# A change to a kernel

A Trainium2 kernel in raw Bass. Each change is traced through the code before it is run; then its result is given, and at the end why.

## The inputs

From the reference program:

~~~python
kernel_name = 'mk_sandwich_d2_jaxref_r8_b6bcf8'
~~~

The reference program's inputs, by name, type and shape:

~~~text
L0_attn_x: float32 [32, 256, 128]
L0_attn_W_q: float32 [64, 128]
L0_attn_W_k: float32 [64, 128]
L0_attn_W_v: float32 [1024, 128]
L0_attn_W_nudge: float32 [16, 4, 4]
L0_attn_chamber_bonus: float32 [16, 16]
L0_attn_W_out: float32 [128, 1024]
L0_attn_simple_roots: float32 [4, 4]
L0_ffn_w1_w: float32 [512, 128]
L0_ffn_w1_s: float32 [512]
L0_ffn_w2_w: float32 [512, 128]
L0_ffn_w2_s: float32 [512]
L0_ffn_h1_w: float32 [512, 512]
L0_ffn_h1_s: float32 [512]
L0_ffn_h2_w: float32 [512, 512]
L0_ffn_h2_s: float32 [512]
L0_ffn_w3_w: float32 [128, 512]
L0_ffn_w3_s: float32 [128]
L1_attn_Wi: float32 [128, 128]
L1_attn_bi: float32 [128]
L1_attn_Wh: float32 [128, 128]
L1_attn_bh: float32 [128]
L1_ffn_gate_w: float32 [128, 32]
L1_ffn_shared_gate_w: float32 [128, 256]
L1_ffn_shared_up_w: float32 [128, 256]
L1_ffn_shared_down_w: float32 [256, 128]
L1_ffn_routed_gate_w: float32 [32, 128, 256]
L1_ffn_routed_up_w: float32 [32, 128, 256]
L1_ffn_routed_down_w: float32 [32, 256, 128]
~~~

## The kernel

This version passes the check below. Parts that the changes do not touch are left out, as marked.

~~~python
from contextlib import ExitStack
import concourse.bass as bass
from concourse import mybir
F32 = mybir.dt.float32
F32R = mybir.dt.float32r
BF16 = mybir.dt.bfloat16
I32 = mybir.dt.int32
ALU = mybir.AluOpType
ACT = mybir.ActivationFunctionType
AX = mybir.AxisListType
P = 128
B, T, D = 32, 256, 128
HEADS, DH, DV = 16, 4, 64
TT = T // P
GH = 4
GROUPS = HEADS // GH
AUG = 32
# ... lines 18 to 21 left out
RING = 8
PAIRS_A = HEADS // 2
# ... lines 24 to 27 left out
CT = CHUNK // P
E = 32
# ... lines 30 to 35 left out
XS, SHARED, THIRD, ROW_ID, OWNER = 0, D, 2 * D, 3 * D, 3 * D + 1
# ... lines 37 to 40 left out
def wait(eng, sem, value):
    if isinstance(value, int) and value <= 0:
        return
    eng.wait_ge(sem, value)
# ... lines 45 to 49 left out
def clear(nc, sems):
    numbers = sorted(sem.num for sem in sems)
    with nc.Block(no_gpsimd_drain=True) as block:
        @block.gpsimd
        def _(pool):
            first = numbers[0]
            for here, following in zip(numbers, numbers[1:] + [None]):
                if following != here + 1:
                    pool.sem_clear(range(first, here + 1))
                    first = following
def mixing_weights(nc, ctx, early):
    def sb(name, shape, dt=F32):
        return ctx.enter_context(nc.sbuf_tensor(name, shape, dt))
# ... lines 63 to 73 left out
def attention_layer(nc, x, w_qk, w_v, w_rot, w_out, bonus0, bonus_step, x1_d, mix, mix_d, room, row_buf, sorted_d):
    with ExitStack() as ctx:
        def sb(name, shape, dt=F32):
            return ctx.enter_context(nc.sbuf_tensor(name, shape, dt))
# ... lines 78 to 84 left out
        wqk = sb("wqk", [P, 2 * HEADS * DH])
# ... lines 86 to 90 left out
        pick = sb("pick", [P, GROUPS, AUG])
# ... lines 92 to 99 left out
        xa = sb("xa", [P, TT, D])
        stat_a = sb("stat_a", [P, TT, 6])
        mv_ya = sb("mv_ya", [P, 2, TT, 2])
        ve_ya = sb("ve_ya", [P, 2, TT])
        rstd_ya = sb("rstd_ya", [P, 2, TT])
        xn = sb("xn", [P, TT, D])
        xnT = [sb(f"xnT{i}", [P, T]) for i in range(2)]
        sq1 = sb("sq1", [P, TT * 2 * HEADS, DH])
# ... lines 108 to 110 left out
        root_t = sb("root_t", [P, TT * 3 * HEADS])
        root_u = sb("root_u", [P, TT * 3 * HEADS])
        qkn = sb("qkn", [P, TT, 2 * HEADS, DH])
        qkT = sb("qkT", [P, T])
        sq2 = sb("sq2", [P, TT, HEADS, DH])
# ... lines 116 to 122 stand in the diff
        q5 = sb("q5", [P, TT, HEADS, DH + 1])
        k5_wide = sb("k5", [P, P + HEADS, DH + 1])
        k5 = k5_wide[:, 0:TT * HEADS, :].rearrange("p (i h) c -> p i h c", i=TT)
        rest = [sb(f"rest{i}", [P, TT * HEADS * (DH + 1)]) for i in range(4)]
        q_part = sb("q_part", [P, 3, TT * HEADS, DH + 1], BF16)
        k_part = sb("k_part", [P, 3, TT * HEADS, DH + 1], BF16)
        q_aug = sb("q_aug", [P, TT * HEADS, AUG], BF16)
# ... lines 130 to 136 stand in the diff
               for i in range(2)]
        views += 2 * SPAN
# ... lines 139 to 144 stand in the diff
        rec_mid = sb("rec_mid", [P, T], BF16)
        rec_parts = sb("rec_parts", [P, T], BF16)
        back_to_r = sb("back_to_r", [P, PAIRS_A, 2, DV], BF16)
        wv_part = [sb(f"wv_{i}", [P, HEADS * DV], F32R) for i in ("high", "low")]
        xnT_part = [[sb(f"xnT{k}_{i}", [P, T], F32R) for i in ("high", "low")] for k in range(2)]
# ... lines 150 to 158 left out
        outp = ps("outp", [P, 2, T])
        total = ps("total", [P, 512])
        spread = ps("spread", [P, 2, T])
        front = ps("front", [P, 512])
        turned = ps("turned", [P, 512])
# ... lines 164 to 172 stand in the diff
        STEPS_K = 5
# ... lines 174 to 180 stand in the diff
            def row(b):
                return [v if 0 <= v < B else None for v in (b, b + 1, b + 2, b + 3, b - 1, b - 2)] + [b % 2]
            for b in range(-3, 3):
                step(*row(b))
            with eng.Fori(0, (B - 6) // 2) as i:
# ... lines 186 to 191 left out
        def _(sp):
            def weights():
                for dst, src in ((wqk[:], w_qk), (wrot[:], w_rot), (wv[:], w_v),
                                 (bon0[:], bonus0.to_broadcast([P, HEADS, 8])),
                                 (bond[:], bonus_step.to_broadcast([P, HEADS, 8])),
                                 (wout[:], w_out.rearrange("(c p) d -> p c d", p=P))):
                    sp.dma_start(dst, src).then_inc(s["w"], 16)
# ... lines 199 to 209 left out
            def step(b, f, n, m, z, y, par):
# ... lines 211 to 217 left out
                if m is not None:
                    wait(sp, s["xn"], m)
                    sp.dma_start(xa[:], x[m].rearrange("(i p) d -> p i d", p=P) if isinstance(m, int)
                                 else x[bass.ds(m, 1)].rearrange("o (i p) d -> p (o i) d", p=P)).then_inc(s["xa"], 16)
                if isinstance(m, int) and m == 0:
                    weights()
# ... lines 224 to 236 left out
        def _(pool):
            def const(ins):
                const.n += 1
                ins.then_inc(s["const"], 1)
                pool.wait_ge(s["const"], const.n)
# ... lines 242 to 244 left out
                                     pattern=[[-1, P]], channel_multiplier=1))
            const(pool.memset(pow_half[:], -0.5))
            const(pool.tensor_copy(ident_b[:], ident[:]))
            def late_constants():
# ... lines 249 to 254 stand in the diff
                for row, fill, base in ((high_row, 1.0, 0), (mid_row, -1.0, -GROUPS), (low_row, -1.0, -2 * GROUPS)):
                    const(pool.memset(row[:], 0.0))
                    const(pool.affine_select(out=row[:].rearrange("p (g j) -> p g j", j=GH),
                                             in_=row[:].rearrange("p (g j) -> p g j", j=GH),
                                             compare_op=ALU.not_equal, fill=fill, base=base,
                                             pattern=[[-1, GROUPS], [-AUG, GH]], channel_multiplier=1))
                const(pool.memset(pick[:], 0.0))
                flat = pick[:].rearrange("p g c -> p (g c)")
                const(pool.memset(flat[:, 0:GROUPS * (AUG + 1) - AUG:AUG + 1], 1.0))
                for row in (GROUPS, 2 * GROUPS):
                    const(pool.memset(flat[:, row:row + GROUPS * (AUG + 1) - AUG:AUG + 1], 1.0))
                const(pool.memset(pick[:, :, 3 * GROUPS:], 1.0))
# ... lines 267 to 270 left out
                const(pool.tensor_tensor(bond[:], bond[:], bon0[:], ALU.subtract))
            def mask(b, p):
                if b is None:
                    return
                wait_apart(pool, s["prob"], HEADS * b + 2 * p + 2, s["const"])
                blocks = prob[:, p % (RING // 2), 0:2].rearrange("p c i q -> p (c i) q")
                pool.affine_select(out=blocks, in_=blocks, compare_op=ALU.is_ge, fill=0.0, base=0,
                                   pattern=[[0, 4], [1, P]], channel_multiplier=-1).then_inc(s["masked"], 1)
            def split(value, part, name, n):
# ... lines 280 to 282 left out
                for k in range(3):
                    pool.tensor_scalar(parts[k], v, 1.0, 0.0, ALU.mult, ALU.add).then_inc(s[name], 1)
                    c += 1
                    if k < 2:
                        wait_apart(pool, s[name], STEPS_K * n + c, s["const"])
                        pool.tensor_tensor(rest[k + (2 if name == "qsplit" else 0)][:], v, parts[k],
                                           ALU.subtract).then_inc(s[name], 1)
                        c += 1
                        wait_apart(pool, s[name], STEPS_K * n + c, s["const"])
                        v = rest[k + (2 if name == "qsplit" else 0)][:]
            def rstd(y, m):
# ... lines 294 to 299 left out
                pool.tensor_scalar(ve_ya[:, h], mv_ya[:, h, :, 1], 1.0, EPS, ALU.mult, ALU.add).then_inc(s["ve"], 1)
                wait_apart(pool, s["ve"], n + 1, s["const"])
                pool.tensor_tensor(rstd_ya[:, h], ve_ya[:, h], pow_half[:, h], ALU.pow).then_inc(s["rstd"], 1)
            def bonus(n, between):
                wait_apart(pool, s["sg"], n + 1, s["const"])
                wait_apart(pool, s["p_bonT"], n, s["const"])
                def did(ins):
                    did.c += 1
                    ins.then_inc(s["bon"], 1)
                    wait_apart(pool, s["bon"], BON * n + did.c, s["const"])
                did.c = 0
                def sig(r, w):
                    return sg[:, :, :, r:r + 1].to_broadcast([P, TT, HEADS, w])
# ... lines 313 to 317 left out
                for r in range(1, 4):
# ... lines 319 to 321 left out
                    sr = sg[:].rearrange("p i h r -> p (i h) r")[:, :, r:r + 1].to_broadcast([P, TT * HEADS, w])
                    did(pool.tensor_tensor(t, pair[:, :, :, 1], pair[:, :, :, 0], ALU.subtract))
                    did(pool.tensor_tensor(t, t, sr, ALU.mult))
                    out = bv[r][:].rearrange("p i h c -> p (i h) c") if r < 3 \
                        else k5_wide[:, 0:TT * HEADS, DH:DH + 1]
# ... lines 327 to 329 left out
            def split_weight(name, k):
# ... lines 331 to 334 left out
                pool.tensor_tensor(low, whole[name][:, k], high.bitcast(F32), ALU.subtract)\
# ... lines 336 to 351 left out
            def step(b, f, n, m, z, y, par):
                if isinstance(m, int) and m == 1:
                    late_constants()
                if f is not None:
                    wait_apart(pool, s["qkn"], f + 1, s["const"])
                    pool.tensor_scalar(k5[:, :, :, 0:DH], qkn[:, :, HEADS:, :], 1.0, 0.0,
                                       ALU.mult, ALU.add).then_inc(s["kcopy"], 1)
                    bonus(f, lambda p: mask(b, p))
                    mask(b, 3)
                    wait_apart(pool, s["kcopy"], f + 1, s["const"])
                    wait_apart(pool, s["p_kaT"], f, s["const"])
                    split(k5, k_part, "ksplit", f)
                    wait_apart(pool, s["ksplit"], STEPS_K * (f + 1), s["const"])
                    kp = k_part[:].rearrange("p k r c -> p r k c")
                    rows = k_aug[:].rearrange("p r (m c) -> p r m c", c=DH)
                    pool.tensor_scalar(rows[:, :, 0:3, :], kp[:, :, :, 0:DH], 1.0, 0.0, ALU.mult, ALU.add)
                    pool.tensor_scalar(rows[:, :, 3:5, :], kp[:, :, 0:2, 0:DH], 1.0, 0.0, ALU.mult, ALU.add)
                    pool.tensor_scalar(rows[:, :, 5, :], kp[:, :, 0, 0:DH], 1.0, 0.0, ALU.mult, ALU.add)
                    pool.tensor_scalar(k_aug[:, :, 27:30], kp[:, :, :, DH], 1.0, 0.0,
                                       ALU.mult, ALU.add).then_inc(s["kaug"], 1)
# ... lines 372 to 380 left out
                if f is not None:
                    wait_apart(pool, s["q5"], f + 1, s["const"])
                    wait_apart(pool, s["p_qaT"], f, s["const"])
                    split(q5[:], q_part, "qsplit", f)
                mask(b, 6)
                if f is not None:
                    wait_apart(pool, s["qsplit"], STEPS_K * (f + 1), s["const"])
                    qp = q_part[:].rearrange("p k r c -> p r k c")
                    rows = q_aug[:].rearrange("p r (m c) -> p r m c", c=DH)
                    for lo, hi, k in ((0, 3, 0), (3, 5, 1), (5, 6, 2)):
                        pool.tensor_scalar(rows[:, :, lo:hi, :],
                                           qp[:, :, k:k + 1, 0:DH].to_broadcast([P, TT * HEADS, hi - lo, DH]),
                                           1.0, 0.0, ALU.mult, ALU.add)
                    pool.tensor_scalar(q_aug[:, :, 24:27], qp[:, :, :, DH], 1.0, 0.0,
                                       ALU.mult, ALU.add).then_inc(s["qaug"], 1)
                if y is not None or m is not None:
                    rstd(y, m)
# ... lines 398 to 400 left out
        def _(pe):
            pe.wait_ge(s["const"], N_IDENT)
            def scores(b, par, p):
# ... lines 404 to 406 left out
                if p == 0:
                    wait(pe, s["qaT"], b + 1)
                    wait(pe, s["kaT"], b + 1)
                wait(pe, s["prob"], HEADS * b + 2 * p)
                for k in range(2):
                    for i in range(2):
                        j = 2 * (p % 2) + i
                        r = slice(AUG * j, AUG * (j + 1))
                        to = score[i][:, P:2 * P] if k else \
                            score[i][:, 0:4 * P].rearrange("p (c q) -> p c q", q=P)[:, 0:3:2, :]
                        m = pe.matmul(to, k_augT[par][r, g, k * P:(k + 1) * P], q_augT[par][r, g, k * P:T],
# ... lines 418 to 423 stand in the diff
                if g == 0:
                    wait(pe, s["val"], 4 * (b + 1))
                wait(pe, s["masked"], PAIRS_A * b + 2 * g + 2)
                wait(pe, s["raw"], GROUPS * b + g)
                def weights(h, k):
                    pair = prob[:, h // 2 % (RING // 2)]
                    return pair[:, 1, h % 2, :] if k else pair[:, 0:3:2, h % 2, :]
                for p in (2 * g, 2 * g + 1):
                    for k in range(2):
                        for j in range(GH):
                            h, v = 2 * p + j // 2, AUG * (j % 2)
                            m = pe.matmul(outp[AUG * j:AUG * (j + 1), p % 2, k * P:T], val[par][:, k, h, v:v + AUG],
                                          weights(h, k), start=(k == 0), stop=(k == 1),
                                          tile_position=(0, AUG * j), skip_group_check=True)
# ... lines 438 to 450 stand in the diff
                if g == 0:
                    wait(pe, s["rec_parts"], z + 1)
                wait(pe, s["onT"], GROUPS * z + g)
                for i in range(2):
# ... lines 455 to 457 left out
            def output(z, par, pieces):
                if z is None:
                    return
                for c in pieces:
                    if c == 0:
                        wait(pe, s["y"], z)
                        wait(pe, s["val"], 4 * min(z + 3, B) if isinstance(z, int) else 4 * (z + 3))
                    wait(pe, s["onT"], GROUPS * z + c // 2 + 1)
                    for i in range(TT):
                        m = pe.matmul(back[:, i * P:(i + 1) * P], onT[1 - par][:, c, i * P:(i + 1) * P],
                                      wout[:, c, :], start=(c == 0 and i == 0), stop=(c == PAIRS_A - 1),
                                      skip_group_check=True)
                if c == PAIRS_A - 1:
                    m.then_inc(s["p_y"], 1)
            def values(f, par, k):
# ... lines 473 to 476 left out
                wait(pe, s["val"], 4 * f + k)
# ... lines 478 to 481 left out
                m.then_inc(s["p_v"], 1)
            def turn_operands(aug, name, f):
                wait(pe, s[name + "aug"], f + 1)
                for g in range(GROUPS):
                    for i in range(TT):
                        o = (g * TT + i) * P
                        mm = pe.transpose(turned_b[:, o:o + P],
                                          aug[:, i * HEADS + GH * g:i * HEADS + GH * (g + 1), :]
                                          .rearrange("p h c -> p (h c)"), ident_b[:])
                mm.then_inc(s[f"p_{name}aT"], 1)
            def step(b, f, n, m, z, y, par):
# ... lines 493 to 495 left out
                if n is not None:
                    wait(pe, s["xn"], n + 1)
                    wait(pe, s["qraw"], n)
                    for i in range(TT):
                        mm = pe.transpose(front[:, i * P:(i + 1) * P], xn[:, i, :], ident[:])
                    mm.then_inc(s["p_xnT"], 1)
                if isinstance(f, int) and f == 0:
                    pe.wait_ge(s["const"], N_CONST)
# ... lines 504 to 506 left out
                if n is not None:
# ... lines 508 to 510 left out
                    for i in range(TT):
                        mm = pe.matmul(front[:, T + i * P:T + (i + 1) * P], xnT[par][:, i * P:(i + 1) * P], wqk[:],
                                       start=True, stop=True)
                    mm.then_inc(s["p_qk"], 1)
# ... lines 515 to 519 left out
                if f is not None:
                    wait(pe, s["bon"], BON * (f + 1))
                    wait(pe, s["qaT"], f)
                    for i in range(TT):
                        mm = pe.matmul(turned[:, i * P:(i + 1) * P], k5_wide[:, i * HEADS:i * HEADS + P, DH], ident[:],
                                       start=True, stop=True)
                    mm.then_inc(s["p_bonT"], 1)
# ... lines 527 to 531 left out
                if n is not None:
                    wait(pe, s["qkn"], n + 1)
                    for i in range(TT):
                        mm = pe.transpose(front[:, i * P:(i + 1) * P], qkn[:, i].rearrange("p h c -> p (h c)"),
                                          ident[:])
                    mm.then_inc(s["p_qkT"], 1)
                values(f, par, 3)
                if f is not None:
                    wait(pe, s["cmax"], f + 1)
                    for i in range(TT):
                        mm = pe.matmul(turned[:, T + i * HEADS:T + (i + 1) * HEADS], cmax[:, i * P:(i + 1) * P],
                                       ident[:, 0:HEADS], start=True, stop=True)
                    mm.then_inc(s["p_cmax"], 1)
                spread_out(z, 2)
                if n is not None:
                    wait(pe, s["qkT"], n + 1)
                    for i in range(TT):
                        mm = pe.matmul(front[:, T + i * P:T + (i + 1) * P], qkT[:, i * P:(i + 1) * P], wrot[:],
                                       start=True, stop=True)
                    mm.then_inc(s["p_rot"], 1)
                if f is not None:
                    wait(pe, s["q5"], f + 1)
# ... lines 554 to 559 left out
                if f is not None:
                    wait(pe, s["kaT"], f + 1)
                    turn_operands(q_aug, "q", f)
                output(z, par, range(5, PAIRS_A))
            rounds(pe, step)
        @block.scalar
        def _(act):
            def weights(b, *heads):
                if b is None:
# ... lines 569 to 574 stand in the diff
                                   ACT.Exp).then_inc(s["prob"], 1)
            def copy_out(b, par, g):
                if b is None:
                    return
                wait(act, s["p_out"], GROUPS * b + g + 1)
                if g == 0:
                    wait(act, s["p_y"], b - 1)
                act.activation(onT[par][:, 2 * g:2 * g + 2, :], outp[:], ACT.Copy).then_inc(s["raw"], 1)
            def copy_values(f, par, k):
                if f is None:
                    return
                if k == 0:
                    wait(act, s["p_out"], GROUPS * (f - 1))
                wait(act, s["p_v"], 4 * f + k + 1)
                act.activation(val[1 - par][:, k // 2, (k % 2) * 8:(k % 2) * 8 + 8, :],
                               back[:, :].rearrange("p (h v) -> p h v", h=8), ACT.Copy).then_inc(s["val"], 1)
            def step(b, f, n, m, z, y, par):
                weights(b, 0, 1)
                copy_out(z, 1 - par, 3)
                weights(b, 2, 3)
                if n is not None:
                    wait(act, s["p_xnT"], n + 1)
                    wait(act, s["p_v"], 4 * (n - 1))
                    act.activation(xnT[par][:], front[:, 0:T], ACT.Copy).then_inc(s["xnT"], 1)
# ... lines 599 to 604 left out
                weights(b, 4, 5)
                if n is not None:
                    act.wait_ge(s["xnT"], n + 1)
                    act.activation(xnT_part[par][0][:], xnT[par][:], ACT.Copy).then_inc(s["xnT_high"], 1)
                copy_out(b, par, 0)
                weights(b, 6, 7)
                copy_values(f, par, 1)
                copy_values(f, par, 2)
                weights(b, 8, 9)
                copy_out(b, par, 1)
                weights(b, 10, 11)
                if n is not None:
                    wait(act, s["p_qkT"], n + 1)
                    act.activation(qkT[:], front[:, 0:T], ACT.Copy).then_inc(s["qkT"], 1)
                copy_values(f, par, 3)
                weights(b, 12, 13)
                if n is not None:
# ... lines 622 to 633 stand in the diff
                                   ACT.Copy).then_inc(s["qaT"], 1)
                if z is not None:
                    wait(act, s["p_y"], z + 1)
                    wait(act, s["yn"], z)
                    act.activation(y_sb[:], back[:, 0:TT * D], ACT.Copy).then_inc(s["y"], 1)
            rounds(act, step)
        @block.vector
        def _(dve):
            def stats(src, stat, half, name, n):
# ... lines 643 to 646 left out
                for i in range(TT):
                    dve.bn_aggr(mv_ya[:, half, i, :], stat[:, i, :]).then_inc(s["mv_" + name], 1)
            FIRST = TT * 2 * HEADS
            def roots(n, f):
# ... lines 651 to 654 left out
                def did(ins):
                    did.c += 1
                    ins.then_inc(s["roots"], 1)
                    dve.wait_ge(s["roots"], RSQ * k + did.c)
# ... lines 659 to 668 left out
            def constants():
# ... lines 670 to 672 left out
                dve.tensor_tensor(wv_part[1][:], wv[:], wv_part[0][:].bitcast(F32),
                                  ALU.subtract).then_inc(s["wv_split"], 1)
                dve.wait_ge(s["const"], N_CONST)
                dve.tensor_tensor(rest_row[:], mid_row[:], low_row[:], ALU.add).then_inc(s["rest_row"], 1)
                dve.wait_ge(s["rest_row"], 1)
                dve.tensor_tensor(back_row[:], high_row[:], rest_row[:], ALU.subtract).then_inc(s["back_row"], 1)
# ... lines 679 to 682 left out
                dve.tensor_reduce(rest_sel[:], rest_row[:], AX.X, ALU.add).then_inc(s["low_sel"], 1)
                dve.tensor_reduce(low_sel[:], low_row[:], AX.X, ALU.add).then_inc(s["low_sel"], 1)
                dve.wait_ge(s["low_sel"], 2)
            dve.wait_ge(s["const"], N_IDENT)
# ... lines 687 to 693 stand in the diff
                dve.tensor_copy(rec_high[:], rec[:]).then_inc(s["rec_high"], 1)
                dve.wait_ge(s["rec_high"], z + 1)
                dve.scalar_tensor_tensor(out=rec_rest[:], in0=rec_high[:], scalar=rest_sel[:, 0:1], in1=rec[:],
                                         op0=ALU.mult, op1=ALU.add).then_inc(s["rec_rest"], 1)
                dve.wait_ge(s["rec_rest"], z + 1)
                dve.tensor_copy(rec_mid[:], rec_rest[:]).then_inc(s["rec_mid"], 1)
# ... lines 700 to 705 stand in the diff
                wait(dve, s["p_bc"], GROUPS * z + g + 1)
                wait(dve, s["raw"], GROUPS * z + g + 1)
                o = onT[1 - par][:, 2 * g:2 * g + 2, :]
                dve.tensor_tensor(o, spread[:], o, ALU.mult).then_inc(s["onT"], 1)
            pieces = [(whole[n], mix[n][0][:], mix[n][1][:]) for n in ("w1", "w2")] + \
                     [(whole["h1"][:, k], mix["h1"][0][:, k], mix["h1"][1][:, k]) for k in range(HC)]
            def split_weight(n):
# ... lines 713 to 716 left out
                dve.tensor_tensor(low, w, high.bitcast(F32), ALU.subtract).then_inc(s["mix_split_v"], 1)
            def step(b, f, n, m, z, y, par):
                if f is not None:
                    dve.wait_ge(s["ssg2"], f + 1)
                reciprocal(z)
# ... lines 722 to 725 left out
                if n is not None:
                    wait(dve, s["sq1"], n + 1)
                    dve.tensor_reduce(ss1[:], sq1[:], AX.X, ALU.add).then_inc(s["ss1"], 1)
                    dve.wait_ge(s["ss1"], n + 1)
                    dve.tensor_scalar(sums[:, 0:FIRST], ss1[:], NORM_MIN2, None, ALU.max).then_inc(s["ssg1"], 1)
                    dve.wait_ge(s["ssg1"], n + 1)
# ... lines 732 to 737 stand in the diff
                if n is not None:
                    wait(dve, s["kcopy"], n)
                    dve.tensor_tensor(qkn[:].rearrange("p i h c -> p (i h) c"),
                                      front[:, T:2 * T].rearrange("p (r c) -> p r c", c=DH),
                                      root[3][:, 0:FIRST].rearrange("p (r o) -> p r o", o=1)
# ... lines 743 to 752 stand in the diff
                    wait(dve, s["qsplit"], STEPS_K * f)
                    wait(dve, s["qraw"], f + 1)
                    dve.scalar_tensor_tensor(out=q5[:, :, :, 0:DH], in0=qraw[:], scalar=0.5,
                                             in1=root[3][:, FIRST:].rearrange("p (i h o) -> p i h o", i=TT, o=1)
                                             .to_broadcast([P, TT, HEADS, DH]), op0=ALU.mult,
                                             op1=ALU.mult).then_inc(s["q4"], 1)
                if last:
                    split_weight(3)
                    split_weight(4)
                if f is not None:
# ... lines 763 to 768 stand in the diff
                    stats(y_sb, stat_y, 0, "y", y)
                if m is not None:
                    wait(dve, s["xa"], 16 * (m + 1))
                    stats(xa[:].rearrange("p i d -> p (i d)"), stat_a, 1, "a", m)
                if n is not None:
                    wait(dve, s["xnT_high"], n + 1)
# ... lines 775 to 799 stand in the diff
                        mm = dve.tensor_scalar(yn[:, i, :], y_sb[:, i * D:(i + 1) * D], mv_ya[:, 0, i, 0:1],
                                               rstd_ya[:, 0, i:i + 1], ALU.subtract, ALU.mult)
                    mm.then_inc(s["yn"], 1)
                    dve.wait_ge(s["yn"], y + 1)
# ... lines 804 to 816 stand in the diff
def part(t, i, n):
    return t[:, i * n:(i + 1) * n] if isinstance(i, int) else t[:, bass.ds(i * n, n)]
def mixing_experts(nc, early, x1_d, mix, wgu, row_buf, sorted_d, gate_up, down, sh_gate_up, sh_down, out):
    with ExitStack() as ctx:
        def sb(name, shape, dt=F32):
            return early.enter_context(nc.sbuf_tensor(name, shape, dt))
# ... lines 823 to 826 left out
        ident, before, ones, pow_half, rev, state = (mix[n] for n in ("ident", "before", "ones", "pow_half", "rev",
                                                                      "state"))
# ... lines 829 to 853 left out
        first = sb("first", [P, CT])
# ... lines 855 to 860 left out
        added, total, behind, fresh, by, moved = (sb(n, [P, E]) for n in ("added", "total_p", "behind", "fresh", "by",
# ... lines 862 to 895 left out
        names = ("const", "xc0", "xc1", "p_xn2T", "xn2", "xn2T", "xn2T_low",
# ... lines 897 to 899 left out
                 "xn4", "p_xn4T", "xn4T", "p_logit", "top", "is_top", "rtop", "first", "onehot",
# ... lines 901 to 911 left out
        N_CONST = 15
# ... lines 913 to 993 left out
        def _(pool):
            def const(ins):
                const.n += 1
                ins.then_inc(s["const"], 1)
                pool.wait_ge(s["const"], const.n)
# ... lines 999 to 1009 left out
            def low_part(c, m):
                if c is not None:
# ... lines 1012 to 1014 left out
                    pool.tensor_tensor(hT_part[1][1][:, m, :], hT[1][:, m, :],
                                       hT_part[1][0][:, m, :].bitcast(F32), ALU.subtract).then_inc(s["h2_low"], 1)
            def rstd(n, c):
# ... lines 1018 to 1031 left out
            def step(p, a, c, v, h, q, z, par):
                if v is not None:
                    rstd("y", v)
                low_part(c, 0)
                if v is not None:
                    rstd("x", v)
# ... lines 1038 to 1042 left out
                if h is not None:
                    rstd("h", h)
                    rstd("e", h)
                if p is not None:
                    rstd("f", p)
            def drain(n2, n1, n0):
                rstd("y", n0)
                rstd("x", n0)
                scatter(n2 - 1, n2 % 2, 0, CT)
                rstd("h", n1)
                rstd("e", n1)
                scatter(n2, n1 % 2, 0, CT)
                rstd("h", n0)
                rstd("e", n0)
# ... lines 1057 to 1075 left out
        def _(pe):
# ... lines 1077 to 1080 left out
            def rnn_step(r, t):
# ... lines 1082 to 1084 left out
                pe.matmul(xi[:, o:o + B], wh_sb[:], state[:, prev:prev + B], start=False, stop=(t == STEPS - 1),
                          skip_group_check=True).then_inc(s["p_step"], 1)
            pe.wait_ge(s["const"], N_CONST)
# ... lines 1088 to 1120 left out
            def recurrence_in(v):
                wait(pe, s["xn3T"], v + 1)
                wait(pe, s["step"], STEPS * v)
                pe.matmul(xi[:, :], wi_sb[:], xn3T[:], start=True, stop=False,
                          skip_group_check=True).then_inc(s["p_xi"], 1)
# ... lines 1126 to 1145 left out
            def step(p, a, c, v, h, q, z, par):
                rnn = recurrence(v)
                def layer(w, src, first, m):
                    if m == 0:
                        wait(pe, s["h3"], HC * c) if first else wait(pe, s["h2"], HC * (c + 1))
                    elif m >= 2:
                        wait(pe, s["h2" if first else "h3"], HC * c + m - 1)
                    for k in range(HC):
                        if m == 0:
                            wait(pe, s["h1_high" if first else "h2"], HC * c + k + 1)
# ... lines 1156 to 1159 left out
                        if not first and k in (0, 2):
                            rnn()
                    for k in range(HC):
                        if m == 0:
                            wait(pe, s["h1_low" if first else "h2_low"], HC * c + k + 1)
                        mm = pe.matmul(main[m % 2][:, :], w[0][:, k, m * P:(m + 1) * P], src[1][:, k, :],
                                       start=False, stop=(k == HC - 1))
                    mm.then_inc(s["p_h1" if first else "p_h2"], 1)
# ... lines 1168 to 1226 left out
                def output(m):
# ... lines 1228 to 1230 left out
                    for k in range(CT):
                        mm = pe.matmul(yp[:, k * P:(k + 1) * P], hT[2][:, m, k * P:(k + 1) * P], w3_sb[:, m, :],
                                       start=(m == 0 and k == 0), stop=(m == HC - 1), skip_group_check=True)
                    if m == HC - 1:
                        mm.then_inc(s["p_y"], 1)
# ... lines 1236 to 1296 left out
            def slots(m, r, g):
                for t, i, now, one, two in tiles_of(m):
# ... lines 1299 to 1310 left out
                    if two:
# ... lines 1312 to 1315 left out
                        for k in range(IC):
                            mm = pe.matmul(bank[:, i * D:(i + 1) * D], hid_gT[i][:, k * P:(k + 1) * P],
                                           wd[:, bass.ds(e, 1), k, :].rearrange("p o d -> p (o d)"),
                                           start=(k == 0), stop=(k == IC - 1))
                        mm.then_inc(s["p_yg"], 1)
                    if one:
                        wait(pe, s["hid_g"], t)
                        wait(pe, s["hid_gT"], t - 1)
                        for k in range(IC):
                            mm = pe.transpose(yp[:, k * P:(k + 1) * P], hid_g[1 - i][:, k * P:(k + 1) * P], ident[:])
                        mm.then_inc(s["p_hT"], 1)
                    if inside(m + 1) and i == 0:
# ... lines 1328 to 1330 left out
                        for k in range(2):
                            mm = pe.transpose(turn[:, k * P:(k + 1) * P], xg[k_][:, k, XS:XS + D], ident[:])
                        mm.then_inc(s["p_xgT"], 1)
            slot_rounds(pe, slots)
        @block.scalar
        def _(act):
            act.wait_ge(s["const"], N_CONST)
            def recurrence(v):
                slots = iter(range(STEPS))
                def rnn(n=1):
                    if v is not None:
                        for _ in range(n):
                            t = next(slots, None)
                            if t is not None:
# ... lines 1345 to 1347 left out
                                act.activation(state[:, t * B:(t + 1) * B], xi[:, t * B:(t + 1) * B], ACT.Tanh,
                                               bias=bias[:]).then_inc(s["step"], 1)
                return rnn
            def shared(q, m, b=2):
                wait(act, s["p_sg"], IC * q + m + 1)
                act.activation(th[m][:], main[b][:, :], ACT.Tanh, scale=0.5).then_inc(s["stanh"], 1)
            def router_turned(q):
# ... lines 1355 to 1357 left out
                act.activation(xn4T[:], turn[:, :], ACT.Copy).then_inc(s["xn4T"], 1)
            def recurrence_turned(v):
                wait(act, s["p_xn3T"], v + 1)
                act.activation(xn3T[:], turn[:, :], ACT.Copy).then_inc(s["xn3T"], 1)
            def shared_out(q, side):
                wait(act, s["p_sd"], q + 1)
                act.activation(row_buf[side][:, :, SHARED:SHARED + D],
                               main[2][:, :].rearrange("p (k d) -> p k d", d=D), ACT.Copy).then_inc(s["sh_out"], 1)
            def gate(q):
                wait(act, s["top"], q + 1)
                act.activation(tanh_top[:], top[:], ACT.Tanh, scale=0.5).then_inc(s["tanh_top"], 1)
            def state_turned(v):
                wait(act, s["p_state"], v + 1)
                wait(act, s["x3"], v)
                act.activation(hs[:].rearrange("p k d -> p (k d)"), turn[:, :], ACT.Copy).then_inc(s["hs"], 1)
            def step(p, a, c, v, h, q, z, par):
                rnn = recurrence(v)
                def middle(m):
                    if c is not None:
# ... lines 1377 to 1380 left out
                        act.activation(hT_part[1][0][:, m, :], main[m % 2][:, :], ACT.Gelu, scale=sc[:, 2, m:m + 1])
                        act.activation(hT[1][:, m, :], main[m % 2][:, :], ACT.Gelu,
                                       scale=sc[:, 2, m:m + 1]).then_inc(s["h2"], 1)
                def high_part(m):
                    if a is not None:
# ... lines 1386 to 1388 left out
                        act.activation(hT_part[0][0][:, m, :], hT[0][:, m, :], ACT.Copy).then_inc(s["h1_high"], 1)
# ... lines 1390 to 1395 left out
                if a is not None:
                    wait(act, s["p_xn2T"], a + 1)
                    wait(act, s["p_g"], HC * a)
                    act.activation(xn2T_part[0][:], turn[:, :], ACT.Copy).then_inc(s["xn2T"], 1)
# ... lines 1400 to 1410 left out
                for m in range(HC):
                    if a is not None:
                        wait(act, s["p_a"], HC * a + m + 1)
                        wait(act, s["h1"], HC * a + m - 1)
                        act.activation(th[m % 2][:], main[2][:, :], ACT.Tanh,
                                       scale=sc_half[:, m:m + 1]).then_inc(s["tanh"], 1)
# ... lines 1417 to 1420 left out
                    if c is not None:
# ... lines 1422 to 1425 left out
                        act.activation(hT[2][:, m, :], main[m % 2][:, :], ACT.Gelu,
                                       scale=sc[:, 3, m:m + 1]).then_inc(s["h3"], 1)
# ... lines 1428 to 1463 left out
            def slots(m, r, g):
                for t, i, now, one, two in tiles_of(m):
# ... lines 1466 to 1469 left out
                    if one:
                        wait(act, s["p_hT"], t)
                        wait(act, s["p_yg"], t - 2)
                        act.activation(hid_gT[1 - i][:], yp[:, 0:I], ACT.Copy).then_inc(s["hid_gT"], 1)
# ... lines 1474 to 1477 left out
        def _(dve):
            dve.wait_ge(s["const"], N_CONST)
# ... lines 1480 to 1486 left out
            def apply(n, out, tiles, done, c):
                wait(dve, s["rs" + n], c + 1)
                for k in range(CT):
                    m = dve.tensor_scalar(out[:, k, :], tiles(k), mv[n][:, k, 0:1], rs[n][:, k:k + 1],
                                          ALU.subtract, ALU.mult)
# ... lines 1492 to 1521 left out
            def choose(q, bank):
# ... lines 1523 to 1534 left out
                dve.tensor_reduce(first[:], rtop[:], AX.X, ALU.max).then_inc(s["first"], 1)
                dve.wait_ge(s["first"], q + 1)
                wait(dve, s["p_rank"], q)
                dve.tensor_tensor(onehot[:], rtop[:], wide(first), ALU.is_equal).then_inc(s["onehot"], 1)
                dve.wait_ge(s["onehot"], q + 1)
            def gated(q, side):
# ... lines 1541 to 1548 left out
                dve.tensor_scalar(rows_i[:, :, OWNER:OWNER + 1].rearrange("p k o -> p (k o)"), first[:], -1.0,
# ... lines 1550 to 1554 left out
            def turn_pages(q, side, bank):
# ... lines 1556 to 1566 left out
                did(dve.tensor_tensor(added[:], new["pages"][:], was["pages"][:], ALU.subtract))
                did(dve.tensor_tensor_scan(out=total[:], data0=ones_e[:], data1=added[:], initial=0.0,
# ... lines 1569 to 1614 left out
            def step(p, a, c, v, h, q, z, par):
                def second_low():
                    wait(dve, s["xn2T"], a + 1)
                    wait(dve, s["p_g"], HC * a)
                    dve.tensor_tensor(xn2T_part[1][:], turn[:, :], xn2T_part[0][:].bitcast(F32),
                                      ALU.subtract).then_inc(s["xn2T_low"], 1)
                def low_part(m):
                    wait(dve, s["h1_high"], HC * a + m + 1)
                    wait(dve, s["p_h1"], HC * a)
                    dve.tensor_tensor(hT_part[0][1][:, m, :], hT[0][:, m, :], hT_part[0][0][:, m, :].bitcast(F32),
                                      ALU.subtract).then_inc(s["h1_low"], 1)
# ... lines 1626 to 1708 left out
            def slots(m, r, g):
                j, n = m - 2, m - 4
                for t, i, now, one, two in tiles_of(m):
# ... lines 1712 to 1720 left out
                    if i == 0 and inside(n):
# ... lines 1722 to 1724 left out
                        for k in range(2):
                            mm = dve.tensor_scalar(res[k_][:, k, :], ysum[r % 2][:, k, :], slot_mv[r % 2][:, k, 0:1],
                                                   slot_rs[r % 2][:, k:k + 1], ALU.subtract, ALU.mult)
                        mm.then_inc(s["slot_yn"], 1)
# ... lines 1729 to 1731 left out
                if inside(j):
# ... lines 1733 to 1741 left out
                    for k in range(2):
                        mm = dve.bn_stats(slot_stat[:, k, :], ysum[r % 2][:, k, :])
                    mm.then_inc(s["slot_stat"], 1)
# ... lines 1745 to 1754 left out
        def sb(name, shape, dt=F32):
            return ctx.enter_context(nc.sbuf_tensor(name, shape, dt))
# ... lines 1757 to 1810 left out
~~~

## The check

Each version is built for the chip and then run in the instruction-level simulator with its race detector on. The run must end, and the outputs must be finite and agree with the reference within bounds. A version can fail by a data race, a semaphore race, a deadlock, NaN or inf, wrong values, a read of memory that it has not written, or a refusal by the build. The simulator fills memory that was never written with NaN and refuses most reads of bytes that still belong to an earlier tile.

## Change 1, to the kernel above

~~~diff
--- before.py
+++ after.py
@@ -116,7 +116,6 @@
         ss2 = sb("ss2", [P, TT, HEADS])
         qraw = sb("qraw", [P, TT, HEADS, DH])
         ek = sb("ek", [P, TT, HEADS, DH])
-        ek1 = sb("ek1", [P, TT, HEADS, DH])
         sg = sb("sg", [P, TT, HEADS, DH])
         bt = [sb(f"bt{i}", [P, TT, HEADS, 8 >> i]) for i in range(4)]
         bv = [sb(f"bv{i}", [P, TT, HEADS, 8 >> i]) for i in range(3)]
@@ -130,7 +129,7 @@
         k_aug = sb("k_aug", [P, TT * HEADS, AUG], BF16)
         q_augT = [sb(f"q_augT{i}", [P, GROUPS, T], BF16) for i in range(2)]
         k_augT = [sb(f"k_augT{i}", [P, GROUPS, T], BF16) for i in range(2)]
-        bonT = sb("bonT", [HEADS, T])
+        lowest = sb("lowest", [HEADS, T])
         cmax = sb("cmax", [P, T])
         views = 10 * HID
         val = [room[:, views + i * SPAN:views + (i + 1) * SPAN].rearrange("p (i h v) -> p i h v", i=TT, h=HEADS)
@@ -139,6 +138,7 @@
         onT = [room[:, views + i * SPAN:views + (i + 1) * SPAN].rearrange("p (c t) -> p c t", t=T) for i in range(2)]
         views += 2 * SPAN
         prob = room[:, views:views + RING * SC].rearrange("p (r c i q) -> p r c i q", c=3, i=2, q=P)
+        folded = sb("folded", [P, 2, GH, P])
         rec = sb("rec", [P, T])
         rec_high = sb("rec_high", [P, T], BF16)
         rec_rest = sb("rec_rest", [P, T])
@@ -164,9 +164,9 @@
         turned_b = turned[:, :].bitcast(BF16)
         back = ps("back", [P, 512])
         names = ("w", "const", "xa", "stat_a", "mv_a", "ve", "rstd", "xn", "p_xnT", "xnT", "p_qk", "sq1", "ss1",
-                 "ssg1", "roots", "qkn", "p_qkT", "qkT", "p_rot", "sq2", "ek", "qraw", "ss2", "ssg2", "ek1",
-                 "sg", "q4", "kcopy", "bon", "p_bonT", "bonT", "cmax", "p_cmax", "q5", "ksplit", "qsplit", "kaug",
-                 "qaug", "p_kaT", "p_qaT", "kaT", "qaT", "p_v", "val", "p_score", "prob", "masked", "p_out", "raw",
+                 "ssg1", "roots", "qkn", "p_qkT", "qkT", "p_rot", "sq2", "ek", "qraw", "ss2", "ssg2",
+                 "sg", "q4", "kcopy", "bon", "p_bonT", "cmax", "p_cmax", "q5", "ksplit", "qsplit", "kaug",
+                 "qaug", "p_kaT", "p_qaT", "kaT", "qaT", "p_v", "val", "p_score", "prob", "masked", "folded", "p_fold", "p_out", "raw",
                  "p_sum", "rec", "rec_high", "rec_rest", "rec_mid", "rec_parts", "rest_row", "wv_split", "low_sel", "back_row", "back_r", "xnT_high", "xnT_low", "p_bc", "onT", "p_y",
                  "y", "stat_y", "mv_y", "yn", "xr", "x1", "x1_out", "mix_w", "mix_split_v", "mix_split_g", "mix_const", "blank", "fill")
         s = {name: sem("a_" + name) for name in names}
@@ -174,7 +174,7 @@
         BON = 11
         RSQ = 10
         N_IDENT = 4
-        N_CONST = 22
+        N_CONST = 23
         ctx.callback(clear, nc, list(s.values()))
         block = ctx.enter_context(nc.Block(no_gpsimd_drain=True))
         def rounds(eng, step):
@@ -249,6 +249,7 @@
                 const(pool.memset(q_aug[:], 0.0))
                 const(pool.memset(k5_wide[:], 0.0))
                 const(pool.memset(cmax[:], 0.0))
+                const(pool.memset(lowest[:], -3.4028234663852886e38))
                 const(pool.memset(k_aug[:], 0.0))
                 const(pool.memset(q_aug[:, :, 27:30], 1.0))
                 const(pool.memset(k_aug[:, :, 24:27], 1.0))
@@ -418,6 +419,13 @@
                                       start=True, stop=True, tile_position=(AUG * j, 0), skip_group_check=True)
                         if k == 1:
                             m.then_inc(s["p_score"], 1)
+            def folded_totals(b, g):
+                wait(pe, s["folded"], GROUPS * b + g + 1)
+                for j in range(GH):
+                    m = pe.matmul(total[AUG * j:AUG * (j + 1), P:T], pick[:, g, :], folded[:, g % 2, j, :],
+                                  start=False, stop=(g == GROUPS - 1), tile_position=(0, AUG * j),
+                                  skip_group_check=True)
+                m.then_inc(s["p_fold"], 1)
             def weighted(b, par, g):
                 if b is None:
                     return
@@ -438,13 +446,16 @@
                 m.then_inc(s["p_out"], 1)
                 if g == 0:
                     wait(pe, s["rec"], b)
-                for k in range(2):
-                    for j in range(GH):
-                        m = pe.matmul(total[AUG * j:AUG * (j + 1), k * P:T], pick[:, g, :],
-                                      weights(GH * g + j, k), start=(g == 0 and k == 0),
-                                      stop=(g == GROUPS - 1 and k == 1), tile_position=(0, AUG * j),
-                                      skip_group_check=True)
+                for j in range(GH):
+                    h = GH * g + j
+                    m = pe.matmul(total[AUG * j:AUG * (j + 1), 0:P], pick[:, g, :],
+                                  prob[:, h // 2 % (RING // 2), 0, h % 2, :], start=(g == 0), stop=(g == GROUPS - 1),
+                                  tile_position=(0, AUG * j), skip_group_check=True)
                 m.then_inc(s["p_sum"], 1)
+                if g > 0:
+                    folded_totals(b, g - 1)
+                if g == GROUPS - 1:
+                    folded_totals(b, g)
             def spread_out(z, g):
                 if z is None:
                     return
@@ -569,6 +580,7 @@
                     return
                 for h in heads:
                     wait(act, s["p_sum"], GROUPS * b + (h - RING) // GH + 1)
+                    wait(act, s["folded"], GROUPS * b + (h - RING) // GH + 1)
                     wait(act, s["p_score"], HEADS * b + h + 1)
                     act.activation(prob[:, h // 2 % (RING // 2), :, h % 2, :],
                                    score[h % BANKS][:, 0:SC].rearrange("p (c q) -> p c q", q=P),
@@ -622,12 +634,16 @@
                     wait(act, s["p_rot"], n + 1)
                     wait(act, s["q4"], n)
                     fr = front[:, T:2 * T].rearrange("p (i k h c) -> p i k h c", i=TT, k=2, c=DH)
-                    act.activation(ek[:], fr[:, :, 1], ACT.Exp, scale=-3.0).then_inc(s["ek"], 1)
+                    act.activation(ek[:], fr[:, :, 1], ACT.Tanh, scale=1.5).then_inc(s["ek"], 1)
                     act.activation(sq2[:], fr[:, :, 0], ACT.Square).then_inc(s["sq2"], 1)
                     act.activation(qraw[:], fr[:, :, 0], ACT.Copy).then_inc(s["qraw"], 1)
                 copy_out(b, par, 2)
                 weights(b, 14, 15)
                 if f is not None:
+                    wait(act, s["p_kaT"], f + 1)
+                    wait(act, s["p_score"], HEADS * (f - 1))
+                    act.activation(k_augT[1 - par][:].rearrange("p g t -> p (g t)"), turned_b[:, :],
+                                   ACT.Copy).then_inc(s["kaT"], 1)
                     wait(act, s["p_qaT"], f + 1)
                     wait(act, s["p_score"], HEADS * (f - 1))
                     act.activation(q_augT[1 - par][:].rearrange("p g t -> p (g t)"), turned_b[:, :],
@@ -687,7 +703,7 @@
             def reciprocal(z):
                 if z is None:
                     return
-                wait(dve, s["p_sum"], GROUPS * (z + 1))
+                wait(dve, s["p_fold"], GROUPS * (z + 1))
                 wait(dve, s["p_bc"], GROUPS * z)
                 dve.reciprocal(rec[:], total[:, 0:T]).then_inc(s["rec"], 1)
                 dve.wait_ge(s["rec"], z + 1)
@@ -700,6 +716,16 @@
                 dve.wait_ge(s["rec_mid"], z + 1)
                 dve.scalar_tensor_tensor(out=rec_parts[:], in0=rec_mid[:], scalar=low_sel[:, 0:1], in1=rec_rest[:],
                                          op0=ALU.mult, op1=ALU.add).then_inc(s["rec_parts"], 1)
+            def fold(b, g):
+                if b is None:
+                    return
+                wait(dve, s["masked"], PAIRS_A * b + 2 * g + 2)
+                wait(dve, s["p_fold"], GROUPS * b + g - 1)
+                first = 2 * g % (RING // 2)
+                dve.tensor_tensor(folded[:, g % 2].rearrange("p (r i) q -> p r (i q)", i=2),
+                                  prob[:, first:first + 2, 1].rearrange("p r i q -> p r (i q)"),
+                                  prob[:, first:first + 2, 2].rearrange("p r i q -> p r (i q)"),
+                                  ALU.add).then_inc(s["folded"], 1)
             def normalise(z, par, g):
                 if z is None:
                     return
@@ -732,6 +758,7 @@
                 if isinstance(n, int) and n == 0:
                     constants()
                 roots(n, f)
+                fold(b, 0)
                 normalise(z, par, 0)
                 if last:
                     split_weight(2)
@@ -743,10 +770,9 @@
                                       .to_broadcast([P, TT * 2 * HEADS, DH]), ALU.mult).then_inc(s["qkn"], 1)
                 if f is not None:
                     wait(dve, s["p_bonT"], f + 1)
-                    dve.tensor_copy(bonT[:], turned[0:HEADS, 0:T]).then_inc(s["bonT"], 1)
-                    dve.wait_ge(s["bonT"], f + 1)
                     wait(dve, s["p_cmax"], f)
-                    dve.tensor_tensor_scan(out=cmax[0:HEADS, :], data0=bonT[:], data1=bonT[:], initial=bonT[:, 0:1],
+                    dve.tensor_tensor_scan(out=cmax[0:HEADS, :], data0=lowest[:], data1=turned[0:HEADS, 0:T],
+                                           initial=lowest[:, 0:1],
                                            op0=ALU.max, op1=ALU.max).then_inc(s["cmax"], 1)
                 normalise(z, par, 1)
                 if f is not None:
@@ -763,6 +789,7 @@
                     wait(dve, s["p_cmax"], f + 1)
                     dve.tensor_scalar(q5[:, :, :, DH], turned[:, T:T + TT * HEADS].rearrange("p (i h) -> p i h", i=TT),
                                       -1.0, None, ALU.mult).then_inc(s["q5"], 1)
+                fold(b, 1)
                 normalise(z, par, 2)
                 if y is not None:
                     wait(dve, s["y"], y + 1)
@@ -775,25 +802,27 @@
                     wait(dve, s["p_v"], 4 * (n - 1))
                     dve.tensor_tensor(xnT_part[par][1][:], xnT[par][:], xnT_part[par][0][:].bitcast(F32),
                                       ALU.subtract).then_inc(s["xnT_low"], 1)
-                if f is not None:
-                    wait(dve, s["p_kaT"], f + 1)
-                    wait(dve, s["p_score"], HEADS * (f - 1))
-                    dve.tensor_copy(k_augT[1 - par][:].rearrange("p g t -> p (g t)"), turned_b[:, :])\
-                       .then_inc(s["kaT"], 1)
                 if last:
                     split_weight(5)
                 if n is not None:
                     wait(dve, s["ek"], n + 1)
                     wait(dve, s["bon"], BON * n)
-                    dve.tensor_scalar(ek1[:], ek[:], 1.0, None, ALU.add).then_inc(s["ek1"], 1)
+                    dve.tensor_scalar(sg[:], ek[:], 0.5, 0.5, ALU.mult, ALU.add).then_inc(s["sg"], 1)
                     wait(dve, s["sq2"], n + 1)
                     dve.tensor_reduce(ss2[:], sq2[:], AX.X, ALU.add).then_inc(s["ss2"], 1)
-                    dve.wait_ge(s["ek1"], n + 1)
-                    dve.reciprocal(sg[:], ek1[:]).then_inc(s["sg"], 1)
                     dve.wait_ge(s["ss2"], n + 1)
                     dve.tensor_scalar(sums[:, FIRST:], ss2[:].rearrange("p i h -> p (i h)"), NORM_MIN2, None,
                                       ALU.max).then_inc(s["ssg2"], 1)
                 normalise(z, par, 3)
+                fold(b, 2)
+                if m is not None:
+                    wait(dve, s["rstd"], m + 1)
+                    wait(dve, s["p_xnT"], m)
+                    for i in range(TT):
+                        mm = dve.tensor_scalar(xn[:, i, :], xa[:, i, :], mv_ya[:, 1, i, 0:1],
+                                               rstd_ya[:, 1, i:i + 1], ALU.subtract, ALU.mult)
+                    mm.then_inc(s["xn"], 1)
+                fold(b, 3)
                 if y is not None:
                     wait(dve, s["rstd"], y + 6)
                     for i in range(TT):
@@ -804,13 +833,6 @@
                     wait(dve, s["xr"], 16 * (y + 1))
                     wait(dve, s["x1_out"], 16 * y)
                     dve.tensor_tensor(x1[:], yn[:], xr[:], ALU.add).then_inc(s["x1"], 1)
-                if m is not None:
-                    wait(dve, s["rstd"], m + 1)
-                    wait(dve, s["p_xnT"], m)
-                    for i in range(TT):
-                        mm = dve.tensor_scalar(xn[:, i, :], xa[:, i, :], mv_ya[:, 1, i, 0:1],
-                                               rstd_ya[:, 1, i:i + 1], ALU.subtract, ALU.mult)
-                    mm.then_inc(s["xn"], 1)
             rounds(dve, step)
 NC = B * T // CHUNK
 STEPS = CHUNK // B
~~~

### Trace

1. The diff, in order.
   - `ek1` goes (2·16·4·4 = 512 B per partition). `bonT` becomes `lowest`, same shape.
   - `folded` `[P, 2, GH, P]` is added (4096 B).
   - Semaphores `ek1`, `bonT` go; `folded`, `p_fold` come. `N_CONST` 22→23, with a Pool memset of `lowest`.
   - PE gains `folded_totals`. `weighted` sums only `total[.., 0:P]` from `prob` c=0.
   - ACT `weights` also waits `folded`. The key Exp becomes Tanh. The `kaT` copy moves from DVE to ACT.
   - DVE: `reciprocal` waits `p_fold`; `fold` is new; the scan reads `turned` directly; `sg` is one tensor_scalar; the `xn` block moves before `fold(b, 3)` and `yn`.

2. Space and counts. Growth is 4096−512 = 3584 B. The allocations left out prevent a total, so no shortage is shown. Semaphores net to zero. One extra `const(...)` matches 22→23, and PE and DVE both wait on `N_CONST`.

3. `lowest`: is it written before its first read? `late_constants` runs at m=1 (b=−2). DVE runs `constants()` at n=0, also b=−2, which holds `dve.wait_ge(s["const"], N_CONST)`. The first scan is at f=0, b=−1. The write comes first.

4. Scan legality and value. data0 is SBUF, data1 is PSUM, and the initial is an SBUF pointer. The Trainium skill allows at most one tensor input from PSUM, and there is exactly one. All operands start at partition 0. Max(max(lowest, state), x) with −FLT_MAX is the running maximum that the old form gave. PE's next write to `turned` waits `s["cmax"], f + 1`, so the direct read is protected; the dropped `bonT` wait guarded only the dropped buffer.

5. Sigmoid. 1/(1+exp(−3x)) = 0.5·tanh(1.5x)+0.5, so the value holds. Who protects `ek` now that the `ek1` wait is gone? ACT waits `s["q4"], n` before rewriting `ek`. Before `q4` of f=n−1, DVE passes `wait(dve, s["p_bonT"], f + 1)`. PE gives that after `BON * (f + 1)`, and Pool's bonus began with `s["sg"], n + 1`. The `sg` instruction had therefore finished reading `ek`. Rewriting `sg` still waits `s["bon"], BON * n`. Closed by a chain of semaphores, not by queue order.

6. Which blocks are summed? `scores` puts k=0 in c=0 and c=2, and k=1 in c=1. Queries 0..127 need c=0; queries 128..255 need c=1 plus c=2. `fold` adds indices 1 and 2. For g=0,1,2,3 `first` is 0,2,0,2, matching pair 2g mod 4. Index j = 2r+i is head 4g+j. Both inputs view as [128, 2, 256], the output likewise. `folded`, `pick` and the `sb` default are F32. The room's dtype is not printed, but `prob` already multiplied with the same `pick`.

7. PSUM bits in `total`. The g=0 matmul for each j has `start=True` on quadrant j and writes columns 0..127. The first `folded_totals(b, 0)` comes after the g=1 sums, with `start=False` on columns 128..255. Would it add to the previous b's sums? The Trainium skill states that `first_mm` clears the bits of the whole 2 KiB bank over the written quadrants, so the first folded matmul overwrites and the next three add. `output` leans on the same rule: c=0, i=1 has `start=False` in `back`. All four quadrants are written, so `reciprocal` over 128 partitions sees data.

8. `total` handover. `reciprocal` waits `p_fold` 4(z+1), signalled after group 3, the last write. PE starts b only after `wait(pe, s["rec"], b)`, so reader and writer of the bank are apart.

9. `folded` slots. `fold(b, g)` waits p_fold ≥ 4b+g−1, which is group g−2's increment. b=0: −1, 0 skipped; g=2 waits 1, g=3 waits 2. b=1, g=0 waits 3 (group 2 of b=0). A middle trip, b=10, g=1, waits 40, all of b=9. b=31, g=3 waits 126, group 1. PE reads after folded ≥ 4b+g+1. Both directions hold.

10. `prob` reuse. Head 8 waits folded 4b+1 and p_sum 4b+1; head 12 waits 4b+2; head 0 of b=1 waits 3; head 4 waits 4. Each names the group eight heads back. `fold` reads after masked 8b+2g+2, and Pool masks only after `prob`. No unguarded access is left.

11. Deadlock through DVE order, middle step. `fold(b, 0)` needs masks 0 and 1 from inside `bonus(f)`, which needs `sg` from the previous step and heads 0..3. Those need folds 2 of b−1, also previous. Heads 4..7 need fold 3 of b−1, preceded only by `xn(m)`, whose `rstd` precedes the end of Pool's step. Heads 8..11 need `fold(b, 0)`, early. Heads 12..15 need `fold(b, 1)`, after `q5`, which waits `p_cmax`; PE reaches that after `values(f, par, 3)`, needing ACT copies that precede heads 8 and 9. No circle in the printed part.

12. Where is `weighted(b, 2)` on PE? It now waits `fold(b, 1)`, which sits after `q5` and thus after `p_cmax`. Placed before the cmax matmul it would lock. Its position is left out. ACT's `copy_out(b, par, 2)` follows the `p_rot` work, which suits a place after `wait(pe, s["q5"], f + 1)`, where lines are also left out. Nothing printed shows the bad order.

13. Group 3. `copy_out(z, 1 - par, 3)` on ACT is in the next step, so its sums follow there. They wait folds 2 and 3, issued in the previous DVE step, before `reciprocal(z)` waits `p_fold`. At the end (z=31) `fold(31, 3)` also precedes it. `fold(b, 3)` needs p_fold 4b+2, from `weighted(b, 2)`.

14. `kaT` on ACT. PE waits `kaT` before turning q, and ACT reaches the copy only after `copy_out(b, par, 2)` and heads 14, 15. After PE's `kaT` wait only the q turn and `output` remain in the step, so score pair 7 and `weighted(b, 2)` would be among earlier lines, not printed. PE's q turn overwrites `turned` only after `kaT`; the next bonus turn waits `qaT`. The copy waits `HEADS * (f - 1)` scores, which frees that parity's `k_augT`. The ACT copy to bf16 equals the q path's form. The removed DVE waits guarded only this copy: `cmax`, `q5`, `qkn` and `sg` carry their own.

15. Moved `xn`. It keeps `rstd` m+1 and `p_xnT` m. For y=m−5, y+6 = m+1, the same value, so `yn` needs nothing new. The two blocks write different buffers.

16. Weighing. No race, bad value or unwritten read follows from the printed lines. Residual risks are the unprinted PE placement and the space total. The riskiest new access is the `start=False` folded matmul into `total[.., P:T]`; the g=0 `start` in the same bank and quadrant, behind `wait(pe, s["rec"], b)`, closes it. The version is expected to pass.

Verdict before the run: it passes the check (chance of passing: 83 in 100).

### Result

The version passed the check. It also gave the right result on a Trainium2 chip.

## Why change 1 passed

A near version produced NaN or inf:

~~~text
NonfiniteError: rec has 3072 nonfinite elements, 9.375%
~~~

From that version to this one:

~~~diff
--- before.py
+++ after.py
@@ -424,5 +424,5 @@
                 for j in range(GH):
                     m = pe.matmul(total[AUG * j:AUG * (j + 1), P:T], pick[:, g, :], folded[:, g % 2, j, :],
-                                  start=(g == 0), stop=(g == GROUPS - 1), tile_position=(0, AUG * j),
+                                  start=False, stop=(g == GROUPS - 1), tile_position=(0, AUG * j),
                                   skip_group_check=True)
                 m.then_inc(s["p_fold"], 1)
~~~

`total` holds two accumulation groups open at once in one bank: plain sums in columns 0 to 127, folded sums in 128 to 255. The rule comes from the Trainium skill's PSUM page: a `first_mm` matmul clears the written bits, not the data, of the whole 2 KiB bank over the quadrants it writes. A later matmul without it overwrites where the bit is clear and adds where it is set.

In the passing version, only the sums with `start=(g == 0)` clear. `folded_totals(b, 0)` runs after the g=1 sums. With `start=False` it finds clear bits in its own columns and overwrites, and groups 1 to 3 add. `wait(pe, s["rec"], b)` keeps PE's next sums behind the read by `reciprocal`.

In the near version, the folded matmul for g=0 had `start=(g == 0)`. It cleared the bits of columns 0 to 127 after the g=0 and g=1 sums. The g=2 sums then overwrote. `pick` for g=2 and for g=3 gives zero in rows 0, 1, 4, 5, 8 and 9 of each quadrant, so the g=3 sums add nothing there, and the reciprocal of zero is inf. That is 6 rows × 4 quadrants × 128 columns = 3072 of 128 × 256 = 32768 elements, or 9.375%, exactly the message. The near version on a chip: not run.

The trace in hindsight. The forecast was right. Step 7 decided it: the g=0 plain sums clear the bank's bits, and the folded matmul with `start=False` first overwrites, then adds. It did not work out what a second clear would do, though the same rule gives it. The recounts hold: waits 3, 40 and 126 in step 9, head waits in step 10, and 4096 − 512 = 3584 B in step 2. Step 12 rests on left-out PE lines for the place of `weighted(b, 2)`, and steps 13 and 14 infer PE order the same way. Step 2 could not total the space. The pass settles these doubts: the kernel builds and does not lock, and the chip result was right too.

To carry over. When an accumulation on trn2 is split into two column ranges of one PSUM bank and quadrant whose groups are open at once, list the matmuls in issue order and check that only the first one issued there carries `start=True` (or, after a memset of the region to 0, none). A second start while the other group is open makes that group's next matmul overwrite its partial sum.
